# A change to a kernel

A Trainium2 kernel in raw Bass. Each change is traced through the code before it is run; then its result is given, and at the end why.

## The inputs

The reference program's inputs, by name, type and shape:

~~~text
L0_attn_x: float32 [16, 256, 128]
L0_attn_W: float32 [128, 512]
L0_attn_b: float32 [512]
L0_attn_input_bias: float32 [128]
L0_attn_scale: float32 [128]
L0_ffn_rW1: float32 [64, 128]
L0_ffn_rb1: float32 [64]
L0_ffn_ln_g: float32 [64]
L0_ffn_ln_b: float32 [64]
L0_ffn_rW2: float32 [8, 64]
L0_ffn_rb2: float32 [8]
L0_ffn_qW: float32 [8, 128, 128]
L0_ffn_qb: float32 [8, 128]
L0_ffn_kW: float32 [8, 128, 128]
L0_ffn_kb: float32 [8, 128]
L0_ffn_vW: float32 [8, 128, 128]
L0_ffn_vb: float32 [8, 128]
L0_ffn_oW: float32 [8, 128, 128]
L0_ffn_ob: float32 [8, 128]
~~~

## The kernel

This version passes the check below. Parts that the changes do not touch are left out, as marked.

~~~python
import concourse.bass as bass
from concourse import mybir
from contextlib import ExitStack
fp32 = mybir.dt.float32
bf16 = mybir.dt.bfloat16
ALU = mybir.AluOpType
ACT = mybir.ActivationFunctionType
AX = mybir.AxisListType
B, T, D = 16, 256, 128
TILES = B * T // 128
GROUPS = TILES // 4
GT = 4 * 128
NE, H, DH = 8, 16, 8
R = D // 2
PAIRS = H // 2
UNITS = 2 * PAIRS
CAP = 10.0
SCALE = float(DH) ** -0.5
BELOW = -3.0e38
def xlstm_moe_attention(nc, x, W, b4, ib, scale, rW1, rb1, ln_g, ln_b, rW2, rb2,
                        qW, qb, kW, kb, vW, vb, oW, ob, out):
    ctx = ExitStack()
    with ctx:
        def sb(name, shape, dt=fp32):
            return ctx.enter_context(nc.sbuf_tensor(name, shape, dt))
        def ps(name, shape):
            return ctx.enter_context(nc.psum_tensor(name, shape, fp32))
        def sem(name):
            return ctx.enter_context(nc.semaphore(name))
        w_gates = sb("w_gates", [128, 4 * D])
        b_gates = sb("b_gates", [128, 4])
        b_in = sb("b_in", [128, 1])
        b_ti = sb("b_ti", [128, 1])
        b_no = sb("b_no", [128, 1])
        scale_bc = sb("scale_bc", [128, D])
        rw1 = sb("rw1", [128, R])
        rw2 = sb("rw2", [2 * R, 2 * NE])
        rb1_bc = sb("rb1_bc", [128, R])
        lng_bc = sb("lng_bc", [128, R])
        lnb_bc = sb("lnb_bc", [128, R])
        rb2_bc = sb("rb2_bc", [128, NE])
# ... lines 42 to 45 left out
        q_b = sb("q_b", [128, PAIRS])
        k_b = sb("k_b", [128, PAIRS])
        v_b = sb("v_b", [128, H * NE * DH])
        ob_w = sb("ob_w", [NE, D])
# ... lines 50 to 56 left out
        xs = sb("xs", [128, TILES * D])
# ... lines 58 to 69 left out
        g_z = sb("g_z", [128, T])
# ... lines 71 to 73 left out
        s_f = sb("s_f", [128, T])
        s_i = sb("s_i", [128, T])
        i_z = sb("i_z", [128, T])
        run_n = sb("run_n", [128, T])
        run_c = sb("run_c", [128, T])
# ... lines 79 to 105 left out
        oh = sb("oh", [128, 4 * NE])
        diff = sb("diff", [128, 2])
        ediff = sb("ediff", [128, 2])
        gsum = sb("gsum", [128, 2])
        g_e = sb("g_e", [128, 2 * 2 * NE])
        oh_w = sb("oh_w", [128, 4 * 128])
        g_w = sb("g_w", [128, 2 * 128])
# ... lines 113 to 125 left out
        ps_t = [ps(f"ps_t{i}", [128, 512]) for i in range(2)]
        ps_v = ps("ps_v", [128, 512])
        ps_m = ps("ps_m", [128, 512])
        names = """x_in w_in w_small zero ident_ready consts b_ready tail_zero
        stats1 mv1_ready ve1_ready rs1_ready xn_ready xn_ps xnT_ready fi_ps r_ready a_ready fi_ready oz_ps oz_ready
        i_ready ea_ready ln_ready f_ready m_ready df_sum df_ready di_ready sf_ready si_ready iz_ready n_ready c_ready
        ne_ready dn_ready rdn_ready h_ready
# ... lines 133 to 142 left out
        def seq(tab, g, per):
            return tab[:, bass.ds(g * per, per)]
        def bc(ap, n):
            return ap.rearrange("p (a o) -> p a o", o=1).to_broadcast([ap.shape[0], ap.shape[1], n])
        def tile2(ap):
            return ap.rearrange("p (a b) -> p a b", a=2)
        def over_tiles(ap):
# ... lines 150 to 152 left out
        @block.sync
        def _(sp):
            xv = x.rearrange("b (h p) d -> p (b h) d", p=128)
            for c in range(4):
                sp.dma_start(xs[:, c * 1024:(c + 1) * 1024].rearrange("p (a d) -> p a d", a=8),
                             xv[:, c * 8:(c + 1) * 8, :]).then_inc(s["x_in"], 16)
            sp.dma_start(q_w[:, :], qW).then_inc(s["w_in"], 16)
            sp.dma_start(k_w[:, :], kW).then_inc(s["w_in"], 16)
            sp.dma_start(v_w[:, :], vW).then_inc(s["w_in"], 16)
            sp.dma_start(o_w[:, :], oW).then_inc(s["w_in"], 16)
            sp.dma_start(v_b[:, :], vb.to_broadcast([128, H * NE * DH])).then_inc(s["w_in"], 16)
            yv = out.rearrange("b (h p) d -> p (b h) d", p=128)
            with sp.Fori(0, B) as b:
                sp.wait_ge(s["y_ready"], b + 2)
                sp.dma_start(yv[:, bass.ds(2 * b, 2), :], tile2(seq(xs, b, 2 * D))).then_inc(s["y_out"], 16)
            sp.wait_ge(s["y_out"], 16 * B)
        @block.gpsimd
        def _(pool):
            pool.sem_inc(s["osum_ready"], 1)
            pool.memset(ident[:, :], 0.0).then_inc(s["zero"], 1)
            pool.wait_ge(s["zero"], 1)
            pool.affine_select(out=ident[:, :], in_=ident[:, :], compare_op=ALU.not_equal, fill=1.0, base=0,
                               pattern=[[-1, 128]], channel_multiplier=1).then_inc(s["ident_ready"], 1)
            pool.memset(mhalf[:, :], -0.5).then_inc(s["consts"], 1)
            pool.memset(cap[:, :], CAP).then_inc(s["consts"], 1)
            for e in range(NE):
                pool.memset(rev[:, e:e + 1], float(NE - e)).then_inc(s["consts"], 1)
# ... lines 180 to 182 left out
            def rsqrt(dst, src, given, done, q):
                pool.wait_ge(s[given], q + 1)
                pool.tensor_tensor(dst[:, :], src[:, :], mhalf[:, :], ALU.pow).then_inc(s[done], 1)
            def xlstm(sl, q):
                if sl == 2:
                    rsqrt(rs1, ve1, "ve1_ready", "rs1_ready", q)
                if sl == 6:
                    pool.wait_ge(s["fi_ready"], q + 1)
                    pool.tensor_tensor(g_i[:, :], g_i[:, :], cap[:, :].to_broadcast([128, T]), ALU.mult).then_inc(s["i_ready"], 1)
                if sl == 9:
                    pool.wait_ge(s["m_ready"], q + 1)
                    pool.tensor_tensor(d_f[:, :], g_r[:, :], run_m[:, 0:T], ALU.add).then_inc(s["df_sum"], 1)
                    pool.tensor_tensor(d_i[:, :], g_i[:, :], run_m[:, 1:T + 1], ALU.subtract).then_inc(s["di_ready"], 1)
                    pool.wait_ge(s["df_sum"], q + 1)
                    pool.tensor_tensor(d_f[:, :], d_f[:, :], run_m[:, 1:T + 1], ALU.subtract).then_inc(s["df_ready"], 1)
                if sl == 11:
                    pool.wait_ge(s["si_ready"], q + 1)
                    pool.tensor_tensor(i_z[:, :], s_i[:, :], g_z[:, :], ALU.mult).then_inc(s["iz_ready"], 1)
            def routing(sl, q):
                if sl == 2:
                    rsqrt(rms, ms, "ms_ready", "rms_ready", q)
                if sl == 4:
                    rsqrt(rs2, ve2, "ve2_ready", "rs2_ready", q)
                if sl == 7:
                    rsqrt(rs3, ve3, "ve3_ready", "rs3_ready", q)
                if sl == 8:
                    pool.wait_ge(s["hrn_ready"], 2 * q + 2)
                    pool.tensor_tensor(tile2(hr_g[:, :]), tile2(hr_n[:, :]), over_tiles(lng_bc[:, :]), ALU.mult).then_inc(s["hrg_ready"], 1)
                    pool.wait_ge(s["hrg_ready"], q + 1)
                    pool.tensor_tensor(tile2(hr_b[:, :]), tile2(hr_g[:, :]), over_tiles(lnb_bc[:, :]), ALU.add).then_inc(s["hrb_ready"], 1)
            def scaled(b, u):
                n = UNITS * b + u
# ... lines 215 to 219 left out
            def summed(b, p):
# ... lines 221 to 224 left out
                pool.tensor_tensor(o_sum[:, p * T:(p + 1) * T], o_m[:, 0:T], o_m[:, T:2 * T],
                                   ALU.add).then_inc(s["osum_ready"], 1)
            def attention(b, q2, q1):
                last = q2 is None
                for sl in range(2, UNITS + 2):
                    if sl > 2 and sl % 2 == 0:
                        summed(b, (sl - 4) // 2)
                    if sl - 1 < UNITS:
                        scaled(b, sl - 1)
                    elif not last:
                        scaled(b + 1, sl - 1 - UNITS)
                    if q2 is not None:
                        routing(sl, q2)
                    if q1 is not None:
                        xlstm(sl, q1)
                summed(b, PAIRS - 1)
            pool.wait_ge(s["w_small"], 16 * NSMALL)
            for sl in range(2, UNITS + 2):
                xlstm(sl, 0)
            for sl in range(2, UNITS + 2):
                routing(sl, 0)
                xlstm(sl, 1)
            scaled(0, 0)
# ... lines 248 to 251 left out
        @block.scalar
        def _(act):
            act.sem_inc(s["pT_ready"], 2)
            act.wait_ge(s["tail_zero"], 1)
            small = [(w_gates[:, :], W), (b_gates[:, :], b4), (b_in[:, :], ib),
                     (scale_bc[:, :], scale.to_broadcast([128, D])), (rw1[:, :], rW1),
                     (rw2[0:R, 0:NE], rW2), (rw2[R:2 * R, NE:2 * NE], rW2),
                     (rb1_bc[:, :], rb1.to_broadcast([128, R])), (lng_bc[:, :], ln_g.to_broadcast([128, R])),
                     (lnb_bc[:, :], ln_b.to_broadcast([128, R])), (rb2_bc[:, :], rb2.to_broadcast([128, NE])),
                     (q_b[:, :], qb), (k_b[:, :], kb), (ob_w[:, :], ob)]
            assert len(small) == NSMALL
            for dst, src in small:
                act.dma_start(dst, src).then_inc(s["w_small"], 16)
            act.wait_ge(s["w_small"], 16 * NSMALL)
            act.activation(b_ti[:, :], b_in[:, :], ACT.Identity, bias=b_gates[:, 0:1]).then_inc(s["b_ready"], 1)
            act.wait_ge(s["b_ready"], 1)
            act.mul(b_ti[:, :], b_ti[:, :], 1.0 / CAP).then_inc(s["b_ready"], 1)
            act.mul(b_no[:, :], b_gates[:, 2:3], -1.0).then_inc(s["b_ready"], 1)
            act.mul(k_b[:, :], k_b[:, :], SCALE).then_inc(s["b_ready"], 1)
            act.wait_ge(s["b_ready"], 4)
            def xlstm_psum(sl, q):
                if sl == 4:
                    act.wait_ge(s["xn_ps"], q + 1)
                    act.activation(x_nT[:, :], ps_m[:, 0:T], ACT.Copy).then_inc(s["xnT_ready"], 1)
                if sl == 5:
                    act.wait_ge(s["fi_ps"], q + 1)
                    act.activation(g_r[:, :], ps_m[:, 0:T], ACT.Relu, bias=b_gates[:, 1:2])
                    act.activation(g_a[:, :], ps_m[:, 0:T], ACT.Abs, bias=b_gates[:, 1:2]).then_inc(s["a_ready"], 1)
                    act.activation(g_i[:, :], ps_m[:, T:2 * T], ACT.Tanh, bias=b_ti[:, 0:1],
                                   scale=1.0 / CAP).then_inc(s["fi_ready"], 1)
                if sl == 8:
                    act.wait_ge(s["oz_ps"], q + 1)
                    act.activation(g_o[:, :], ps_m[:, 0:T], ACT.Exp, bias=b_no[:, 0:1], scale=-1.0)
                    act.activation(g_z[:, :], ps_m[:, T:2 * T], ACT.Tanh, bias=b_gates[:, 3:4]).then_inc(s["oz_ready"], 1)
            def xlstm_log(sl, q):
                if sl == 7:
                    act.wait_ge(s["ea_ready"], q + 1)
                    act.activation(g_a[:, :], g_a[:, :], ACT.Ln, bias=1.0).then_inc(s["ln_ready"], 1)
            def xlstm_exp(sl, q):
                if sl == 6:
                    act.wait_ge(s["a_ready"], q + 1)
                    act.activation(g_a[:, :], g_a[:, :], ACT.Exp, scale=-1.0).then_inc(s["ea_ready"], 1)
                if sl == 10:
                    act.wait_ge(s["di_ready"], q + 1)
                    act.activation(s_i[:, :], d_i[:, :], ACT.Exp).then_inc(s["si_ready"], 1)
                    act.wait_ge(s["df_ready"], q + 1)
                    act.activation(s_f[:, :], d_f[:, :], ACT.Exp).then_inc(s["sf_ready"], 1)
            def xlstm(sl, q):
                xlstm_psum(sl, q)
                xlstm_log(sl, q)
                xlstm_exp(sl, q)
            def routing(sl, q):
                if sl == 2:
                    act.wait_ge(s["h_ps"], q + 1)
                    for j in range(2):
                        act.activation(sq[:, j * 128:(j + 1) * 128], ps_m[:, j * 128:(j + 1) * 128], ACT.Square,
                                       accum_out=ssq[:, j:j + 1]).then_inc(s["ssq_ready"], 1)
                    act.activation(h_tok[:, :], ps_m[:, 0:T], ACT.Copy).then_inc(s["htok_ready"], 1)
                if sl == 6:
                    act.wait_ge(s["xn2_ps"], q + 1)
                    act.activation(x_hT[:, :], ps_m[:, 0:T], ACT.Copy).then_inc(s["xhT_ready"], 1)
                if sl == 9:
                    act.wait_ge(s["hrT_ps"], q + 1)
                    act.activation(hr_T[:, :], ps_m[:, 0:128], ACT.Relu).then_inc(s["hrT_ready"], 1)
                if sl == 13:
                    act.wait_ge(s["diff_ready"], q + 1)
                    act.activation(ediff[:, :], diff[:, :], ACT.Exp).then_inc(s["ediff_ready"], 1)
                if sl == 15:
                    act.wait_ge(s["gT_ps"], q + 1)
                    act.activation(g_T[:, :], ps_m[0:NE, 0:T], ACT.Copy).then_inc(s["gT_ready"], 1)
                if sl == 14:
                    if later(q):
                        act.wait_ge(s["v_ps"], PAIRS * q)
                    act.activation(x_cur[:, :], x_hT[:, :], ACT.Copy).then_inc(s["xcur_ready"], 1)
            def exps(b, u):
                n = UNITS * b + u
                act.wait_ge(s["negmax_ready"], n + 1)
                for c in range(4):
                    act.activation(prob[u % 4][:, c * T:(c + 1) * T], ps_s[u % 2][:, c * T:(c + 1) * T], ACT.Exp,
                                   bias=negmax[:, (u % 4) * 4 + c:(u % 4) * 4 + c + 1],
                                   accum_out=den[:, (u % 4) * 4 + c:(u % 4) * 4 + c + 1]).then_inc(s["probs_ready"], 1)
            def to_sbuf(b, u, h):
                n = UNITS * b + u
                act.wait_ge(s["pT_ps"], 2 * n + 1 + h)
                act.activation(probT[u % 2][:, h * 512:(h + 1) * 512], ps_t[h][:, :], ACT.Copy).then_inc(s["pT_ready"], 1)
            def attention(b, q2, q1):
                for sl in range(2, UNITS + 2):
                    to_sbuf(b, sl - 2, 0)
                    if q2 is not None:
                        routing(sl, q2)
                    if q1 is not None:
                        xlstm_psum(sl, q1)
                    to_sbuf(b, sl - 2, 1)
                    if q1 is not None:
                        xlstm_log(sl, q1)
                    if sl < UNITS:
                        exps(b, sl)
                    elif q2 is not None:
                        exps(b + 1, sl - UNITS)
                    if q1 is not None:
                        xlstm_exp(sl, q1)
            for sl in range(2, UNITS + 2):
                xlstm(sl, 0)
            for sl in range(2, UNITS + 2):
                routing(sl, 0)
                xlstm(sl, 1)
            exps(0, 0)
# ... lines 359 to 364 left out
        def _(dve):
            dve.sem_inc(s["y_ready"], 1)
            dve.sem_inc(s["om_ready"], 1)
            dve.memset(rw2[:, :], 0.0).then_inc(s["tail_zero"], 1)
            def moments(st, mv, ve, src, width, n_stats, n_mv, n_ve, q):
                for j in range(2):
# ... lines 371 to 377 left out
            def x_tiles(q):
                return [xs[:, bass.ds(q * 2 * D + j * D, D)] for j in range(2)]
            def xlstm(sl, q):
                if sl == 2:
                    moments(st1, mv1, ve1, x_tiles(q), D, "stats1", "mv1_ready", "ve1_ready", q)
                if sl == 3:
                    dve.wait_ge(s["rs1_ready"], q + 1)
                    for j in range(2):
                        dve.tensor_scalar(x_n[:, j * D:(j + 1) * D], x_tiles(q)[j], mv1[:, 2 * j:2 * j + 1],
                                          rs1[:, j:j + 1], ALU.subtract, ALU.mult).then_inc(s["xn_ready"], 1)
                if sl == 8:
                    dve.wait_ge(s["ln_ready"], q + 1)
                    dve.scalar_tensor_tensor(g_r[:, :], g_r[:, :], -1.0, g_a[:, :], ALU.mult,
                                             ALU.subtract).then_inc(s["f_ready"], 1)
                    dve.wait_ge(s["i_ready"], q + 1)
                    dve.wait_ge(s["f_ready"], q + 1)
                    dve.tensor_tensor_scan(run_m[:, 1:T + 1], g_r[:, :], g_i[:, :], 0.0, ALU.add,
                                           ALU.max).then_inc(s["m_ready"], 1)
                if sl == 11:
                    dve.wait_ge(s["sf_ready"], q + 1)
                    dve.tensor_tensor_scan(run_n[:, :], s_f[:, :], s_i[:, :], 0.0, ALU.mult, ALU.add).then_inc(s["n_ready"], 1)
                if sl == 12:
                    dve.wait_ge(s["n_ready"], q + 1)
                    dve.tensor_scalar(run_n[:, :], run_n[:, :], 1e-6, None, ALU.add).then_inc(s["ne_ready"], 1)
                    dve.wait_ge(s["iz_ready"], q + 1)
                    dve.tensor_tensor_scan(run_c[:, :], s_f[:, :], i_z[:, :], 0.0, ALU.mult, ALU.add).then_inc(s["c_ready"], 1)
                    dve.wait_ge(s["ne_ready"], q + 1)
                    dve.wait_ge(s["oz_ready"], q + 1)
                    dve.scalar_tensor_tensor(dn[:, :], g_o[:, :], 1.0, run_n[:, :], ALU.add, ALU.mult).then_inc(s["dn_ready"], 1)
                if 13 <= sl < 17:
                    k = sl - 13
                    if k == 0:
                        dve.wait_ge(s["dn_ready"], q + 1)
                    dve.reciprocal(rdn[:, k * 64:(k + 1) * 64], dn[:, k * 64:(k + 1) * 64]).then_inc(s["rdn_ready"], 1)
                if sl == 17:
                    dve.wait_ge(s["c_ready"], q + 1)
                    dve.wait_ge(s["rdn_ready"], 4 * q + 4)
                    dve.tensor_tensor(hid[:, :], run_c[:, :], rdn[:, :], ALU.mult).then_inc(s["h_ready"], 1)
            steps = [0]
            def choose(rank, q):
                def step(ins):
                    steps[0] += 1
                    ins.then_inc(s["top"], 1)
                    dve.wait_ge(s["top"], TOP_STEPS * q + steps[0])
                lg3, eq3 = tile2(lg[:, :]), tile2(eq[:, :])
                o = tile2(oh[:, rank * 2 * NE:(rank + 1) * 2 * NE])
# ... lines 424 to 429 left out
                step(dve.tensor_tensor(o, eq3, bc(hit[:, :], NE), ALU.is_equal))
                if rank == 0:
                    step(dve.scalar_tensor_tensor(lg3, o, BELOW, lg3, ALU.mult, ALU.add))
            def gates(q):
                def step(ins):
                    steps[0] += 1
                    ins.then_inc(s["top"], 1)
                    dve.wait_ge(s["top"], TOP_STEPS * q + steps[0])
                steps[0] = 11
                g = [gate[:, bass.ds(r * TILES + 2 * q, 2)] for r in range(2)]
                dve.wait_ge(s["ediff_ready"], q + 1)
                step(dve.tensor_scalar(gsum[:, :], ediff[:, :], 1.0, None, ALU.add))
                step(dve.reciprocal(gsum[:, :], gsum[:, :]))
                dve.tensor_scalar(g[0], gsum[:, :], 1.0, None, ALU.mult)
                step(dve.tensor_tensor(g[1], ediff[:, :], gsum[:, :], ALU.mult))
                for r in range(2):
                    step(dve.tensor_tensor(tile2(g_e[:, r * 2 * NE:(r + 1) * 2 * NE]),
                                           tile2(oh[:, r * 2 * NE:(r + 1) * 2 * NE]), bc(g[r], NE), ALU.mult))
                assert steps[0] == TOP_STEPS
                dve.tensor_tensor(tile2(g_w[:, :])[:, :, 0:NE], tile2(g_e[:, 0:2 * NE]), tile2(g_e[:, 2 * NE:4 * NE]),
                                  ALU.add).then_inc(s["gw_ready"], 1)
            def routing(sl, q):
                if sl == 2:
                    dve.wait_ge(s["ssq_ready"], 2 * q + 2)
                    dve.tensor_scalar(ms[:, :], ssq[:, :], 1.0 / D, 1e-8, ALU.mult, ALU.add).then_inc(s["ms_ready"], 1)
                if sl == 3:
                    dve.wait_ge(s["htok_ready"], q + 1)
                    dve.wait_ge(s["rms_ready"], q + 1)
                    for j in range(2):
                        h_j = h_tok[:, j * D:(j + 1) * D]
                        dve.scalar_tensor_tensor(h_j, h_j, rms[:, j:j + 1], scale_bc[:, :], ALU.mult,
                                                 ALU.mult).then_inc(s["h3_ready"], 1)
                    dve.wait_ge(s["h3_ready"], 2 * q + 2)
                    dve.tensor_tensor(seq(xs, q, 2 * D), seq(xs, q, 2 * D), h_tok[:, :], ALU.add).then_inc(s["x1_ready"], 1)
                if sl == 4:
                    dve.wait_ge(s["x1_ready"], q + 1)
                    moments(st2, mv2, ve2, x_tiles(q), D, "stats2", "mv2_ready", "ve2_ready", q)
                if sl == 5:
                    dve.wait_ge(s["rs2_ready"], q + 1)
                    for j in range(2):
                        dve.tensor_scalar(x_n2[:, j * D:(j + 1) * D], x_tiles(q)[j], mv2[:, 2 * j:2 * j + 1],
                                          rs2[:, j:j + 1], ALU.subtract, ALU.mult).then_inc(s["xn2_ready"], 1)
                if sl == 7:
                    dve.wait_ge(s["hr_ps"], q + 1)
                    dve.tensor_tensor(tile2(hr[:, :]), tile2(ps_m[:, 0:2 * R]), over_tiles(rb1_bc[:, :]),
                                      ALU.add).then_inc(s["hr_ready"], 1)
                    dve.wait_ge(s["hr_ready"], q + 1)
                    moments(st3, mv3, ve3, [hr[:, j * R:(j + 1) * R] for j in range(2)], R, "stats3", "mv3_ready", "ve3_ready", q)
                if sl == 8:
# ... lines 479 to 491 left out
                if sl == 12:
                    for c in range(4):
                        src = oh[:, c * NE:(c + 1) * NE].rearrange("p (o e f) -> p o e f", o=1, f=1)
                        dst = oh_w[:, c * 128:(c + 1) * 128].rearrange("p (h e d) -> p h e d", h=2, e=NE)
                        dve.tensor_copy(dst, src.to_broadcast([128, 2, NE, DH])).then_inc(s["ohw_ready"], 1)
                if sl == 13:
                    dve.wait_ge(s["mask_ps"], q + 1)
                    dve.tensor_scalar(seq(mask, q, 2 * T), ps_m[:, :], 1.0, None, ALU.mult).then_inc(s["mask_ready"], 1)
                if sl == 14:
                    gates(q)
                if sl == 16:
                    dve.wait_ge(s["ob_ps"], q + 1)
                    dve.tensor_tensor(seq(xs, q, 2 * D), seq(xs, q, 2 * D), ps_m[:, 0:2 * D], ALU.add).then_inc(s["ob_ready"], 1)
            def qk_evac(b, p):
                n = PAIRS * b + p
                if p == 0:
                    dve.wait_ge(s["mask_ready"], b + 1)
                dve.wait_ge(s["qk_ps"], n + 1)
                qp = ps_m[:, 0:T].rearrange("p (o t) -> p o t", o=1).to_broadcast([128, 2, T])
                dve.scalar_tensor_tensor(tile2(q_m[p % 2][:, :]), qp, q_b[:, p:p + 1], tile2(seq(mask, b, 2 * T)),
                                         ALU.add, ALU.mult).then_inc(s["q_ready"], 1)
                dve.tensor_scalar(k_m[p % 2][:, :], ps_m[:, T:2 * T], SCALE, k_b[:, p:p + 1],
                                  ALU.mult, ALU.add).then_inc(s["k_ready"], 1)
            def v_evac(b, p):
                n = PAIRS * b + p
                dve.wait_ge(s["v_ps"], n + 1)
                dve.tensor_tensor(tile2(v_m[p % 4][:, :]), tile2(ps_m[:, 0:2 * 128]),
                                  over_tiles(v_b[:, p * 128:(p + 1) * 128]), ALU.add).then_inc(s["v_ready"], 1)
            def maxes(b, u):
                n = UNITS * b + u
                dve.wait_ge(s["scores_ready"], n + 1)
                dve.tensor_reduce(negmax[:, (u % 4) * 4:(u % 4) * 4 + 4],
                                  ps_s[u % 2][:, :].rearrange("p (c k) -> p c k", c=4), AX.X, ALU.max,
                                  negate=True).then_inc(s["negmax_ready"], 1)
# ... lines 526 to 533 left out
            def masked(b, p):
                n = PAIRS * b + p
                dve.wait_ge(s["pv_ps"], 2 * n + 2)
                dve.wait_ge(s["osum_ready"], n + 1)
                dve.tensor_tensor(o_m[:, :], ps_v[:, :], seq(mask, b, 2 * T), ALU.mult).then_inc(s["om_ready"], 1)
            def attention(b, q2, q1):
                last = q2 is None
                for sl in range(2, UNITS + 2):
                    if sl - 1 < UNITS:
                        factors(b, sl - 1)
                    elif not last:
                        factors(b + 1, sl - 1 - UNITS)
                    if q2 is not None:
                        routing(sl, q2)
                    if sl < UNITS:
                        maxes(b, sl)
                    elif not last:
                        maxes(b + 1, sl - UNITS)
                    p = sl // 2 + 1
                    evac = qk_evac if sl % 2 == 0 else v_evac
                    if p < PAIRS:
                        evac(b, p)
                    elif not last:
                        evac(b + 1, p - PAIRS)
                    if sl % 2 == 1:
                        masked(b, (sl - 2) // 2)
                    if q1 is not None:
                        xlstm(sl, q1)
                dve.wait_ge(s["out_ps"], b + 2)
                dve.tensor_tensor(seq(xs, b, 2 * D), ps_m[:, 0:2 * D], seq(xs, b, 2 * D), ALU.add).then_inc(s["y_ready"], 1)
            dve.wait_ge(s["x_in"], 16 * 4)
            dve.wait_ge(s["w_small"], 16 * NSMALL)
            dve.wait_ge(s["consts"], 12)
            for sl in range(2, UNITS + 2):
                xlstm(sl, 0)
            for sl in range(2, UNITS + 2):
                routing(sl, 0)
                xlstm(sl, 1)
            dve.wait_ge(s["w_in"], 16 * 5)
            dve.wait_ge(s["b_ready"], 4)
            qk_evac(0, 0)
            v_evac(0, 0)
            maxes(0, 0)
# ... lines 577 to 585 left out
        def _(pe):
            pe.sem_inc(s["out_ps"], 1)
            pe.wait_ge(s["ident_ready"], 1)
            pe.wait_ge(s["w_small"], 16 * NSMALL)
            def xlstm(sl, q, alone):
                if sl == 4:
                    pe.wait_ge(s["xn_ready"], 2 * q + 2)
                    if alone and q == 1:
                        pe.wait_ge(s["htok_ready"], 1)
                    for j in range(2):
                        last = pe.transpose(ps_m[:, j * 128:(j + 1) * 128], x_n[:, j * 128:(j + 1) * 128], ident[:, :])
                    last.then_inc(s["xn_ps"], 1)
                if sl == 5:
                    pe.wait_ge(s["xnT_ready"], q + 1)
                    pe.matmul(ps_m[:, 0:T], w_gates[:, D:2 * D], x_nT[:, :], start=True, stop=True)
                    pe.matmul(ps_m[:, T:2 * T], w_gates[:, 0:D], x_nT[:, :], start=True, stop=True).then_inc(s["fi_ps"], 1)
                if sl == 8:
                    pe.wait_ge(s["fi_ready"], q + 1)
                    if alone and q == 1:
                        pe.wait_ge(s["hr_ready"], 1)
                    pe.matmul(ps_m[:, 0:T], w_gates[:, 2 * D:3 * D], x_nT[:, :], start=True, stop=True)
                    pe.matmul(ps_m[:, T:2 * T], w_gates[:, 3 * D:4 * D], x_nT[:, :], start=True, stop=True).then_inc(s["oz_ps"], 1)
            def routing(sl, q, alone):
                if sl == 2:
                    pe.wait_ge(s["h_ready"], q + 1)
                    for j in range(2):
                        last = pe.transpose(ps_m[:, j * 128:(j + 1) * 128], hid[:, j * 128:(j + 1) * 128], ident[:, :])
                    last.then_inc(s["h_ps"], 1)
                if sl == 6:
                    pe.wait_ge(s["xn2_ready"], 2 * q + 2)
                    if alone:
                        pe.wait_ge(s["fi_ready"], 2)
                    for j in range(2):
                        last = pe.transpose(ps_m[:, j * 128:(j + 1) * 128], x_n2[:, j * 128:(j + 1) * 128], ident[:, :])
                    last.then_inc(s["xn2_ps"], 1)
                if sl == 7:
                    pe.wait_ge(s["xhT_ready"], q + 1)
                    for j in range(2):
                        last = pe.matmul(ps_m[:, j * R:(j + 1) * R], x_hT[:, j * 128:(j + 1) * 128], rw1[:, :], start=True, stop=True)
                    last.then_inc(s["hr_ps"], 1)
                if sl == 9:
                    pe.wait_ge(s["hrb_ready"], q + 1)
                    if alone:
                        pe.wait_ge(s["oz_ready"], 2)
                    pe.transpose(ps_m[:, 0:128], hr_b[:, :], ident[:, :]).then_inc(s["hrT_ps"], 1)
                if sl == 10:
                    pe.wait_ge(s["hrT_ready"], q + 1)
                    pe.matmul(ps_m[:, 0:2 * NE], hr_T[:, :], rw2[:, :], start=True, stop=True).then_inc(s["lg_ps"], 1)
                if sl == 13:
                    pe.wait_ge(s["ohw_ready"], 4 * q + 4)
                    for c in range(4):
                        last = pe.transpose(ps_m[:, c * 128:(c + 1) * 128], oh_w[:, c * 128:(c + 1) * 128], ident[:, :])
                    last.then_inc(s["mask_ps"], 1)
                if sl == 15:
                    pe.wait_ge(s["gw_ready"], q + 1)
                    if alone:
                        pe.wait_ge(s["mask_ready"], 1)
                    for j in range(2):
                        last = pe.transpose(ps_m[:, j * 128:(j + 1) * 128], g_w[:, j * 128:(j + 1) * 128], ident[:, :])
                    last.then_inc(s["gT_ps"], 1)
                if sl == 16:
                    pe.wait_ge(s["gT_ready"], q + 1)
                    for j in range(2):
                        last = pe.matmul(ps_m[:, j * D:(j + 1) * D], g_T[:, j * 128:(j + 1) * 128], ob_w[:, :], start=True, stop=True)
                    last.then_inc(s["ob_ps"], 1)
            routing_read = {2: "htok_ready", 6: "xhT_ready", 7: "hr_ready", 9: "hrT_ready", 10: "lg_ready",
                            13: "mask_ready", 15: "gT_ready", 16: "ob_ready"}
            xlstm_read = {4: "xnT_ready", 5: "fi_ready", 8: "oz_ready"}
            def qk_proj(b, p):
                pe.matmul(ps_m[:, 0:T], q_w[:, p * 128:(p + 1) * 128], x_cur[:, :], start=True, stop=True)
                pe.matmul(ps_m[:, T:2 * T], k_w[:, p * 128:(p + 1) * 128], x_cur[:, :], start=True,
                          stop=True).then_inc(s["qk_ps"], 1)
            def v_proj(b, p):
                pe.wait_ge(s["k_ready"], PAIRS * b + p + 1)
                for c in range(2):
                    last = pe.matmul(ps_m[:, c * 128:(c + 1) * 128], x_cur[:, c * 128:(c + 1) * 128],
# ... lines 662 to 710 left out
            def attention(b, q2, q1):
                last = q2 is None
                for sl in range(2, UNITS + 2):
                    p = sl // 2 + 1
                    n = PAIRS * b + p
                    routes, runs = q2 is not None and sl in routing_read, q1 is not None and sl in xlstm_read
                    to_keys(b, sl - 2)
                    if sl == 2:
                        pe.wait_ge(s["y_ready"], b + 1)
                    elif routes or runs or (sl % 2 == 0 and (p <= PAIRS or not last)):
                        pe.wait_ge(s["v_ready" if sl % 2 == 0 else "k_ready"], n if sl % 2 == 0 else n + 1)
                    if routes:
                        routing(sl, q2, False)
                    if runs:
                        xlstm(sl, q1, False)
                    if sl < UNITS:
                        scores(b, sl)
                    elif not last:
                        scores(b + 1, sl - UNITS)
                    if routes:
                        pe.wait_ge(s[routing_read[sl]], q2 + 1)
                    if runs:
                        pe.wait_ge(s[xlstm_read[sl]], q1 + 1)
                    proj = qk_proj if sl % 2 == 0 else v_proj
                    if p < PAIRS:
                        proj(b, p)
                    elif not last:
                        if sl == UNITS - 2:
                            pe.wait_ge(s["xcur_ready"], q2 + 1)
                        proj(b + 1, p - PAIRS)
                    values(b, sl - 2)
                if not last:
                    pe.wait_ge(s["v_ready"], PAIRS * (b + 1) + 2)
                project(b)
            for sl in range(2, UNITS + 2):
                xlstm(sl, 0, True)
            for sl in range(2, UNITS + 2):
                if sl == 2:
                    pe.wait_ge(s["oz_ready"], 1)
                routing(sl, 0, True)
                xlstm(sl, 1, True)
            pe.wait_ge(s["w_in"], 16 * 5)
            pe.wait_ge(s["xcur_ready"], 1)
            pe.wait_ge(s["ob_ready"], 1)
            qk_proj(0, 0)
            v_proj(0, 0)
# ... lines 757 to 763 left out
                attention(b, b + 1, b + 2)
            attention(B - 2, B - 1, None)
            attention(B - 1, None, None)
NSMALL = 14
TOP_STEPS = 16
def kernel(**inputs):
    import numpy as np
# ... lines 771 to 789 left out
    args = [nc.dram_tensor("in_" + k, v.shape, mybir.dt.from_np(v.dtype), kind="ExternalInput").ap()
            for k, v in arrays.items()]
    out = nc.dram_tensor("out_0", (B, T, D), fp32, kind="ExternalOutput").ap()
# ... lines 793 to 796 left out
~~~

## The check

Each version is built for the chip and then run in the instruction-level simulator with its race detector on. The run must end, and the outputs must be finite and agree with the reference within bounds. A version can fail by a data race, a semaphore race, a deadlock, NaN or inf, wrong values, a read of memory that it has not written, or a refusal by the build. The simulator fills memory that was never written with NaN and refuses most reads of bytes that still belong to an earlier tile. The race detector takes semaphore waits and drains, with what follows from them, as order. Queue order serves between TensorE's matmuls and transposes, except in the row-tile case below; on another engine it does not order a compute instruction's write after an earlier compute instruction's read, whatever the distance. It also counts as data races, when nothing orders them, two engines on one PSUM bank and 32-partition quadrant, reads included; two matmuls from different row tiles of one tiling mode into one bank and quadrant; and two Pool instructions in which different Q7 cores both read or both write the same 16 partitions, the cores being counted from each operand's start partition. A wait on an engine's compute instruction covers its earlier compute instructions. Most reads of SBUF or PSUM bytes last written under another tensor's name are refused, padding included.

## Change 1, to the kernel above

~~~diff
--- before.py
+++ after.py
@@ -126,7 +126,7 @@
         ps_t = [ps(f"ps_t{i}", [128, 512]) for i in range(2)]
         ps_v = ps("ps_v", [128, 512])
         ps_m = ps("ps_m", [128, 512])
-        names = """x_in w_in w_small zero ident_ready consts b_ready tail_zero
+        names = """x_in x_first w_in w_first w_small kb_ready zero ident_ready consts b_ready tail_zero
         stats1 mv1_ready ve1_ready rs1_ready xn_ready xn_ps xnT_ready fi_ps r_ready a_ready fi_ready oz_ps oz_ready
         i_ready ea_ready ln_ready f_ready m_ready df_sum df_ready di_ready sf_ready si_ready iz_ready n_ready c_ready
         ne_ready dn_ready rdn_ready h_ready
@@ -153,14 +153,24 @@
         @block.sync
         def _(sp):
             xv = x.rearrange("b (h p) d -> p (b h) d", p=128)
-            for c in range(4):
-                sp.dma_start(xs[:, c * 1024:(c + 1) * 1024].rearrange("p (a d) -> p a d", a=8),
-                             xv[:, c * 8:(c + 1) * 8, :]).then_inc(s["x_in"], 16)
+            sp.dma_start(xs[:, 0:4 * D].rearrange("p (a d) -> p a d", a=4), xv[:, 0:4, :]).then_inc(s["x_first"], 16)
+            small = [(scale_bc[:, :], scale.to_broadcast([128, D])), (rw1[:, :], rW1),
+                     (rb1_bc[:, :], rb1.to_broadcast([128, R])), (lng_bc[:, :], ln_g.to_broadcast([128, R])),
+                     (lnb_bc[:, :], ln_b.to_broadcast([128, R])), (rb2_bc[:, :], rb2.to_broadcast([128, NE])),
+                     (q_b[:, :], qb), (k_b[:, :], kb), (ob_w[:, :], ob)]
+            assert len(small) + 2 == NSMALL
+            for dst, src in small:
+                sp.dma_start(dst, src).then_inc(s["w_small"], 16)
+            sp.wait_ge(s["tail_zero"], 1)
+            sp.dma_start(rw2[0:R, 0:NE], rW2).then_inc(s["w_small"], 16)
+            sp.dma_start(rw2[R:2 * R, NE:2 * NE], rW2).then_inc(s["w_small"], 16)
             sp.dma_start(q_w[:, :], qW).then_inc(s["w_in"], 16)
             sp.dma_start(k_w[:, :], kW).then_inc(s["w_in"], 16)
             sp.dma_start(v_w[:, :], vW).then_inc(s["w_in"], 16)
+            sp.dma_start(v_b[:, :], vb.to_broadcast([128, H * NE * DH])).then_inc(s["w_in"], 16)
             sp.dma_start(o_w[:, :], oW).then_inc(s["w_in"], 16)
-            sp.dma_start(v_b[:, :], vb.to_broadcast([128, H * NE * DH])).then_inc(s["w_in"], 16)
+            sp.dma_start(xs[:, 4 * D:16 * D].rearrange("p (a d) -> p a d", a=12), xv[:, 4:16, :]).then_inc(s["x_in"], 16)
+            sp.dma_start(xs[:, 16 * D:].rearrange("p (a d) -> p a d", a=TILES - 16), xv[:, 16:, :]).then_inc(s["x_in"], 16)
             yv = out.rearrange("b (h p) d -> p (b h) d", p=128)
             with sp.Fori(0, B) as b:
                 sp.wait_ge(s["y_ready"], b + 2)
@@ -195,7 +205,7 @@
                     pool.tensor_tensor(d_i[:, :], g_i[:, :], run_m[:, 1:T + 1], ALU.subtract).then_inc(s["di_ready"], 1)
                     pool.wait_ge(s["df_sum"], q + 1)
                     pool.tensor_tensor(d_f[:, :], d_f[:, :], run_m[:, 1:T + 1], ALU.subtract).then_inc(s["df_ready"], 1)
-                if sl == 11:
+                if sl == 12:
                     pool.wait_ge(s["si_ready"], q + 1)
                     pool.tensor_tensor(i_z[:, :], s_i[:, :], g_z[:, :], ALU.mult).then_inc(s["iz_ready"], 1)
             def routing(sl, q):
@@ -238,9 +248,9 @@
                     if q1 is not None:
                         xlstm(sl, q1)
                 summed(b, PAIRS - 1)
-            pool.wait_ge(s["w_small"], 16 * NSMALL)
             for sl in range(2, UNITS + 2):
                 xlstm(sl, 0)
+            pool.wait_ge(s["w_small"], 16 * NSMALL)
             for sl in range(2, UNITS + 2):
                 routing(sl, 0)
                 xlstm(sl, 1)
@@ -252,23 +262,15 @@
         @block.scalar
         def _(act):
             act.sem_inc(s["pT_ready"], 2)
-            act.wait_ge(s["tail_zero"], 1)
-            small = [(w_gates[:, :], W), (b_gates[:, :], b4), (b_in[:, :], ib),
-                     (scale_bc[:, :], scale.to_broadcast([128, D])), (rw1[:, :], rW1),
-                     (rw2[0:R, 0:NE], rW2), (rw2[R:2 * R, NE:2 * NE], rW2),
-                     (rb1_bc[:, :], rb1.to_broadcast([128, R])), (lng_bc[:, :], ln_g.to_broadcast([128, R])),
-                     (lnb_bc[:, :], ln_b.to_broadcast([128, R])), (rb2_bc[:, :], rb2.to_broadcast([128, NE])),
-                     (q_b[:, :], qb), (k_b[:, :], kb), (ob_w[:, :], ob)]
-            assert len(small) == NSMALL
-            for dst, src in small:
-                act.dma_start(dst, src).then_inc(s["w_small"], 16)
-            act.wait_ge(s["w_small"], 16 * NSMALL)
+            act.dma_start(w_gates[:, :], W).then_inc(s["w_first"], 16)
+            act.dma_start(b_gates[:, :], b4).then_inc(s["w_first"], 16)
+            act.dma_start(b_in[:, :], ib).then_inc(s["w_first"], 16)
+            act.wait_ge(s["w_first"], 16 * 3)
             act.activation(b_ti[:, :], b_in[:, :], ACT.Identity, bias=b_gates[:, 0:1]).then_inc(s["b_ready"], 1)
             act.wait_ge(s["b_ready"], 1)
             act.mul(b_ti[:, :], b_ti[:, :], 1.0 / CAP).then_inc(s["b_ready"], 1)
             act.mul(b_no[:, :], b_gates[:, 2:3], -1.0).then_inc(s["b_ready"], 1)
-            act.mul(k_b[:, :], k_b[:, :], SCALE).then_inc(s["b_ready"], 1)
-            act.wait_ge(s["b_ready"], 4)
+            act.wait_ge(s["b_ready"], 3)
             def xlstm_psum(sl, q):
                 if sl == 4:
                     act.wait_ge(s["xn_ps"], q + 1)
@@ -279,15 +281,14 @@
                     act.activation(g_a[:, :], ps_m[:, 0:T], ACT.Abs, bias=b_gates[:, 1:2]).then_inc(s["a_ready"], 1)
                     act.activation(g_i[:, :], ps_m[:, T:2 * T], ACT.Tanh, bias=b_ti[:, 0:1],
                                    scale=1.0 / CAP).then_inc(s["fi_ready"], 1)
-                if sl == 8:
+                if sl == 11:
                     act.wait_ge(s["oz_ps"], q + 1)
                     act.activation(g_o[:, :], ps_m[:, 0:T], ACT.Exp, bias=b_no[:, 0:1], scale=-1.0)
                     act.activation(g_z[:, :], ps_m[:, T:2 * T], ACT.Tanh, bias=b_gates[:, 3:4]).then_inc(s["oz_ready"], 1)
-            def xlstm_log(sl, q):
+            def xlstm_sbuf(sl, q):
                 if sl == 7:
                     act.wait_ge(s["ea_ready"], q + 1)
                     act.activation(g_a[:, :], g_a[:, :], ACT.Ln, bias=1.0).then_inc(s["ln_ready"], 1)
-            def xlstm_exp(sl, q):
                 if sl == 6:
                     act.wait_ge(s["a_ready"], q + 1)
                     act.activation(g_a[:, :], g_a[:, :], ACT.Exp, scale=-1.0).then_inc(s["ea_ready"], 1)
@@ -298,8 +299,7 @@
                     act.activation(s_f[:, :], d_f[:, :], ACT.Exp).then_inc(s["sf_ready"], 1)
             def xlstm(sl, q):
                 xlstm_psum(sl, q)
-                xlstm_log(sl, q)
-                xlstm_exp(sl, q)
+                xlstm_sbuf(sl, q)
             def routing(sl, q):
                 if sl == 2:
                     act.wait_ge(s["h_ps"], q + 1)
@@ -313,10 +313,10 @@
                 if sl == 9:
                     act.wait_ge(s["hrT_ps"], q + 1)
                     act.activation(hr_T[:, :], ps_m[:, 0:128], ACT.Relu).then_inc(s["hrT_ready"], 1)
-                if sl == 13:
+                if sl == 12:
                     act.wait_ge(s["diff_ready"], q + 1)
                     act.activation(ediff[:, :], diff[:, :], ACT.Exp).then_inc(s["ediff_ready"], 1)
-                if sl == 15:
+                if sl == 16:
                     act.wait_ge(s["gT_ps"], q + 1)
                     act.activation(g_T[:, :], ps_m[0:NE, 0:T], ACT.Copy).then_inc(s["gT_ready"], 1)
                 if sl == 14:
@@ -343,15 +343,15 @@
                         xlstm_psum(sl, q1)
                     to_sbuf(b, sl - 2, 1)
                     if q1 is not None:
-                        xlstm_log(sl, q1)
+                        xlstm_sbuf(sl, q1)
                     if sl < UNITS:
                         exps(b, sl)
                     elif q2 is not None:
                         exps(b + 1, sl - UNITS)
-                    if q1 is not None:
-                        xlstm_exp(sl, q1)
             for sl in range(2, UNITS + 2):
                 xlstm(sl, 0)
+            act.wait_ge(s["w_small"], 16 * NSMALL)
+            act.mul(k_b[:, :], k_b[:, :], SCALE).then_inc(s["kb_ready"], 1)
             for sl in range(2, UNITS + 2):
                 routing(sl, 0)
                 xlstm(sl, 1)
@@ -399,11 +399,12 @@
                 if sl == 12:
                     dve.wait_ge(s["n_ready"], q + 1)
                     dve.tensor_scalar(run_n[:, :], run_n[:, :], 1e-6, None, ALU.add).then_inc(s["ne_ready"], 1)
-                    dve.wait_ge(s["iz_ready"], q + 1)
-                    dve.tensor_tensor_scan(run_c[:, :], s_f[:, :], i_z[:, :], 0.0, ALU.mult, ALU.add).then_inc(s["c_ready"], 1)
                     dve.wait_ge(s["ne_ready"], q + 1)
                     dve.wait_ge(s["oz_ready"], q + 1)
                     dve.scalar_tensor_tensor(dn[:, :], g_o[:, :], 1.0, run_n[:, :], ALU.add, ALU.mult).then_inc(s["dn_ready"], 1)
+                if sl == 14:
+                    dve.wait_ge(s["iz_ready"], q + 1)
+                    dve.tensor_tensor_scan(run_c[:, :], s_f[:, :], i_z[:, :], 0.0, ALU.mult, ALU.add).then_inc(s["c_ready"], 1)
                 if 13 <= sl < 17:
                     k = sl - 13
                     if k == 0:
@@ -430,24 +431,26 @@
                 step(dve.tensor_tensor(o, eq3, bc(hit[:, :], NE), ALU.is_equal))
                 if rank == 0:
                     step(dve.scalar_tensor_tensor(lg3, o, BELOW, lg3, ALU.mult, ALU.add))
-            def gates(q):
+            def gates(part, q):
                 def step(ins):
                     steps[0] += 1
                     ins.then_inc(s["top"], 1)
                     dve.wait_ge(s["top"], TOP_STEPS * q + steps[0])
-                steps[0] = 11
+                steps[0] = 11 if part == 0 else 14
                 g = [gate[:, bass.ds(r * TILES + 2 * q, 2)] for r in range(2)]
-                dve.wait_ge(s["ediff_ready"], q + 1)
-                step(dve.tensor_scalar(gsum[:, :], ediff[:, :], 1.0, None, ALU.add))
-                step(dve.reciprocal(gsum[:, :], gsum[:, :]))
-                dve.tensor_scalar(g[0], gsum[:, :], 1.0, None, ALU.mult)
-                step(dve.tensor_tensor(g[1], ediff[:, :], gsum[:, :], ALU.mult))
-                for r in range(2):
-                    step(dve.tensor_tensor(tile2(g_e[:, r * 2 * NE:(r + 1) * 2 * NE]),
-                                           tile2(oh[:, r * 2 * NE:(r + 1) * 2 * NE]), bc(g[r], NE), ALU.mult))
-                assert steps[0] == TOP_STEPS
-                dve.tensor_tensor(tile2(g_w[:, :])[:, :, 0:NE], tile2(g_e[:, 0:2 * NE]), tile2(g_e[:, 2 * NE:4 * NE]),
-                                  ALU.add).then_inc(s["gw_ready"], 1)
+                if part == 0:
+                    dve.wait_ge(s["ediff_ready"], q + 1)
+                    step(dve.tensor_scalar(gsum[:, :], ediff[:, :], 1.0, None, ALU.add))
+                    step(dve.reciprocal(gsum[:, :], gsum[:, :]))
+                    dve.tensor_scalar(g[0], gsum[:, :], 1.0, None, ALU.mult)
+                    step(dve.tensor_tensor(g[1], ediff[:, :], gsum[:, :], ALU.mult))
+                else:
+                    for r in range(2):
+                        step(dve.tensor_tensor(tile2(g_e[:, r * 2 * NE:(r + 1) * 2 * NE]),
+                                               tile2(oh[:, r * 2 * NE:(r + 1) * 2 * NE]), bc(g[r], NE), ALU.mult))
+                    assert steps[0] == TOP_STEPS
+                    dve.tensor_tensor(tile2(g_w[:, :])[:, :, 0:NE], tile2(g_e[:, 0:2 * NE]), tile2(g_e[:, 2 * NE:4 * NE]),
+                                      ALU.add).then_inc(s["gw_ready"], 1)
             def routing(sl, q):
                 if sl == 2:
                     dve.wait_ge(s["ssq_ready"], 2 * q + 2)
@@ -459,9 +462,9 @@
                         h_j = h_tok[:, j * D:(j + 1) * D]
                         dve.scalar_tensor_tensor(h_j, h_j, rms[:, j:j + 1], scale_bc[:, :], ALU.mult,
                                                  ALU.mult).then_inc(s["h3_ready"], 1)
+                if sl == 4:
                     dve.wait_ge(s["h3_ready"], 2 * q + 2)
                     dve.tensor_tensor(seq(xs, q, 2 * D), seq(xs, q, 2 * D), h_tok[:, :], ALU.add).then_inc(s["x1_ready"], 1)
-                if sl == 4:
                     dve.wait_ge(s["x1_ready"], q + 1)
                     moments(st2, mv2, ve2, x_tiles(q), D, "stats2", "mv2_ready", "ve2_ready", q)
                 if sl == 5:
@@ -498,8 +501,10 @@
                     dve.wait_ge(s["mask_ps"], q + 1)
                     dve.tensor_scalar(seq(mask, q, 2 * T), ps_m[:, :], 1.0, None, ALU.mult).then_inc(s["mask_ready"], 1)
                 if sl == 14:
-                    gates(q)
-                if sl == 16:
+                    gates(0, q)
+                if sl == 15:
+                    gates(1, q)
+                if sl == 17:
                     dve.wait_ge(s["ob_ps"], q + 1)
                     dve.tensor_tensor(seq(xs, q, 2 * D), seq(xs, q, 2 * D), ps_m[:, 0:2 * D], ALU.add).then_inc(s["ob_ready"], 1)
             def qk_evac(b, p):
@@ -545,32 +550,37 @@
                         factors(b + 1, sl - 1 - UNITS)
                     if q2 is not None:
                         routing(sl, q2)
+                    if q1 is not None and sl == 3:
+                        xlstm(sl, q1)
+                    p = sl // 2 + 1
+                    evac = qk_evac if sl % 2 == 0 else v_evac
+                    if sl == UNITS + 1 and not last:
+                        evac(b + 1, p - PAIRS)
                     if sl < UNITS:
                         maxes(b, sl)
                     elif not last:
                         maxes(b + 1, sl - UNITS)
-                    p = sl // 2 + 1
-                    evac = qk_evac if sl % 2 == 0 else v_evac
                     if p < PAIRS:
                         evac(b, p)
-                    elif not last:
+                    elif not last and sl != UNITS + 1:
                         evac(b + 1, p - PAIRS)
                     if sl % 2 == 1:
                         masked(b, (sl - 2) // 2)
-                    if q1 is not None:
+                    if q1 is not None and sl != 3:
                         xlstm(sl, q1)
                 dve.wait_ge(s["out_ps"], b + 2)
                 dve.tensor_tensor(seq(xs, b, 2 * D), ps_m[:, 0:2 * D], seq(xs, b, 2 * D), ALU.add).then_inc(s["y_ready"], 1)
-            dve.wait_ge(s["x_in"], 16 * 4)
-            dve.wait_ge(s["w_small"], 16 * NSMALL)
+            dve.wait_ge(s["x_first"], 16)
             dve.wait_ge(s["consts"], 12)
             for sl in range(2, UNITS + 2):
                 xlstm(sl, 0)
+            dve.wait_ge(s["w_small"], 16 * NSMALL)
             for sl in range(2, UNITS + 2):
                 routing(sl, 0)
                 xlstm(sl, 1)
+            dve.wait_ge(s["x_in"], 16 * 2)
             dve.wait_ge(s["w_in"], 16 * 5)
-            dve.wait_ge(s["b_ready"], 4)
+            dve.wait_ge(s["kb_ready"], 1)
             qk_evac(0, 0)
             v_evac(0, 0)
             maxes(0, 0)
@@ -586,7 +596,7 @@
         def _(pe):
             pe.sem_inc(s["out_ps"], 1)
             pe.wait_ge(s["ident_ready"], 1)
-            pe.wait_ge(s["w_small"], 16 * NSMALL)
+            pe.wait_ge(s["w_first"], 16 * 3)
             def xlstm(sl, q, alone):
                 if sl == 4:
                     pe.wait_ge(s["xn_ready"], 2 * q + 2)
@@ -599,10 +609,10 @@
                     pe.wait_ge(s["xnT_ready"], q + 1)
                     pe.matmul(ps_m[:, 0:T], w_gates[:, D:2 * D], x_nT[:, :], start=True, stop=True)
                     pe.matmul(ps_m[:, T:2 * T], w_gates[:, 0:D], x_nT[:, :], start=True, stop=True).then_inc(s["fi_ps"], 1)
-                if sl == 8:
+                if sl == 11:
                     pe.wait_ge(s["fi_ready"], q + 1)
                     if alone and q == 1:
-                        pe.wait_ge(s["hr_ready"], 1)
+                        pe.wait_ge(s["lg_ready"], 1)
                     pe.matmul(ps_m[:, 0:T], w_gates[:, 2 * D:3 * D], x_nT[:, :], start=True, stop=True)
                     pe.matmul(ps_m[:, T:2 * T], w_gates[:, 3 * D:4 * D], x_nT[:, :], start=True, stop=True).then_inc(s["oz_ps"], 1)
             def routing(sl, q, alone):
@@ -625,32 +635,32 @@
                     last.then_inc(s["hr_ps"], 1)
                 if sl == 9:
                     pe.wait_ge(s["hrb_ready"], q + 1)
-                    if alone:
-                        pe.wait_ge(s["oz_ready"], 2)
                     pe.transpose(ps_m[:, 0:128], hr_b[:, :], ident[:, :]).then_inc(s["hrT_ps"], 1)
                 if sl == 10:
                     pe.wait_ge(s["hrT_ready"], q + 1)
                     pe.matmul(ps_m[:, 0:2 * NE], hr_T[:, :], rw2[:, :], start=True, stop=True).then_inc(s["lg_ps"], 1)
                 if sl == 13:
                     pe.wait_ge(s["ohw_ready"], 4 * q + 4)
+                    if alone:
+                        pe.wait_ge(s["oz_ready"], 2)
                     for c in range(4):
                         last = pe.transpose(ps_m[:, c * 128:(c + 1) * 128], oh_w[:, c * 128:(c + 1) * 128], ident[:, :])
                     last.then_inc(s["mask_ps"], 1)
-                if sl == 15:
+                if sl == 16:
                     pe.wait_ge(s["gw_ready"], q + 1)
                     if alone:
                         pe.wait_ge(s["mask_ready"], 1)
                     for j in range(2):
                         last = pe.transpose(ps_m[:, j * 128:(j + 1) * 128], g_w[:, j * 128:(j + 1) * 128], ident[:, :])
                     last.then_inc(s["gT_ps"], 1)
-                if sl == 16:
+                if sl == 17:
                     pe.wait_ge(s["gT_ready"], q + 1)
                     for j in range(2):
                         last = pe.matmul(ps_m[:, j * D:(j + 1) * D], g_T[:, j * 128:(j + 1) * 128], ob_w[:, :], start=True, stop=True)
                     last.then_inc(s["ob_ps"], 1)
             routing_read = {2: "htok_ready", 6: "xhT_ready", 7: "hr_ready", 9: "hrT_ready", 10: "lg_ready",
-                            13: "mask_ready", 15: "gT_ready", 16: "ob_ready"}
-            xlstm_read = {4: "xnT_ready", 5: "fi_ready", 8: "oz_ready"}
+                            13: "mask_ready", 16: "gT_ready", 17: "ob_ready"}
+            xlstm_read = {4: "xnT_ready", 5: "fi_ready", 11: "oz_ready"}
             def qk_proj(b, p):
                 pe.matmul(ps_m[:, 0:T], q_w[:, p * 128:(p + 1) * 128], x_cur[:, :], start=True, stop=True)
                 pe.matmul(ps_m[:, T:2 * T], k_w[:, p * 128:(p + 1) * 128], x_cur[:, :], start=True,
@@ -744,6 +754,7 @@
                 project(b)
             for sl in range(2, UNITS + 2):
                 xlstm(sl, 0, True)
+            pe.wait_ge(s["w_small"], 16 * NSMALL)
             for sl in range(2, UNITS + 2):
                 if sl == 2:
                     pe.wait_ge(s["oz_ready"], 1)
@@ -764,7 +775,7 @@
                 attention(b, b + 1, b + 2)
             attention(B - 2, B - 1, None)
             attention(B - 1, None, None)
-NSMALL = 14
+NSMALL = 11
 TOP_STEPS = 16
 def kernel(**inputs):
     import numpy as np
~~~

### Trace

1. The hunks in order.
- Names: adds `x_first`, `w_first`, `kb_ready`.
- `sp`: x splits into 4 + 12 + 16 tiles (`x_first`, `x_in`). Nine small loads and two `rw2` loads go on `w_small`, five loads on `w_in`.
- Pool `xlstm`: `i_z` moves from sl 11 to 12. The Pool `w_small` wait moves after `xlstm(sl, 0)`.
- `act` head: three loads on `w_first`; the `k_b` scaling leaves the head.
- ACT `xlstm_psum`: `g_o`, `g_z` move from sl 8 to 11. `xlstm_log` and `xlstm_exp` merge into `xlstm_sbuf`.
- ACT `routing`: `ediff` 13 to 12, `g_T` 15 to 16. `k_b` is scaled after the first xlstm loop, on `kb_ready`.
- DVE: the `run_c` scan moves from 12 to 14; `gates` splits over 14 and 15; the `x1` add moves to 4; the `ob` add moves to 17; `attention` reorders `xlstm` at 3 and `evac` at 17; the head waits change.
- PE: the oz matmuls move to 11 and wait `lg_ready`; the `oz_ready` wait moves from 9 to 13; g_w transposes go to 16 and ob matmuls to 17; the read tables and head waits change.
- `NSMALL` 14 to 11.

2. Loads. `small` in `sp` has scale_bc, rw1, rb1_bc, lng_bc, lnb_bc, rb2_bc, q_b, k_b, ob_w: 9, and 9 + 2 = 11 = NSMALL. The waits for 16 * 11 = 176 need every one of these loads in full, as the Trainium skill's DMA page requires of a completion count. `w_first` gets 48 and is awaited at 48; `w_in` gets 80 and is awaited at 80; `x_in` gets 32 and is awaited at `16 * 2`. `rw2` loads follow `sp.wait_ge(s["tail_zero"], 1)`, which the DVE memset meets before any DVE wait. This closes.

3. x before first read. `x_first` covers xs tiles 0 to 3. Prologue `x_tiles(0)` reads tiles 0, 1 and `x_tiles(1)` reads 2, 3. `routing(sl, 0)` rewrites tiles 0, 1 only. Tiles 4 and up are first read by `xlstm` with q1 = 2 in attention, after the DVE's `x_in` wait. Closed.

4. Biases. ACT waits `w_first` 48, makes `b_ti`, waits `b_ready` 1, then has two more increments and waits 3: 1 + 2 = 3. `k_b` is scaled after `w_small` 176, and DVE waits `kb_ready` 1 before `qk_evac(0, 0)`. Pool's `xlstm` at q = 0 reads only its own constants and xlstm buffers, so the later Pool `w_small` wait is enough. PE reads `w_gates` after 48. Closed.

5. PSUM bank `ps_m`, prologue, second loop. PE order is: h transposes (after `oz_ready` 1), xn (after `htok_ready` 1), fi (after `xnT_ready` 2), xn2 (after `fi_ready` 2), hr (after `xhT_ready` 1), hrT at 9 (after `hrb_ready` 1), lg (after `hrT_ready` 1), oz at 11 (after `lg_ready` 1), mask at 13 (after `oz_ready` 2), gT at 16 (after `mask_ready` 1), ob (after `gT_ready` 1).
 Does dropping the `oz_ready` wait at 9 leave a reader alive? The last reader before 9 is the DVE `hr` add; `hrb_ready` comes from Pool's use of `hr_n`, and `rsqrt(rs3, ...)` follows moments, which follow `hr_ready`. The ACT reads of fi ended at `fi_ready` 2. Closed. The producer of `lg_ready` is in lines left out; its name is already a reader mark in `routing_read`.

6. Now `g_z`, whose writer moved. ACT writes it with
 `act.activation(g_z[:, :], ps_m[:, T:2 * T], ACT.Tanh, ...).then_inc(s["oz_ready"], 1)` at sl 11. Pool reads it with
 `pool.wait_ge(s["si_ready"], q + 1)` and `pool.tensor_tensor(i_z[:, :], s_i[:, :], g_z[:, :], ALU.mult)` at sl 12.
 Which wait orders that read after that write? Pool never waits `oz_ready` in the printed xlstm. `si_ready` comes from ACT at sl 10: `act.activation(s_i[:, :], d_i[:, :], ACT.Exp).then_inc(s["si_ready"], 1)`. Before the change, `g_z` was written at sl 8, earlier on ACT than `s_i`, so a wait on `s_i` covered it. Now the ACT order is s_i (10), s_f (10), g_o (11), g_z (11): the increment precedes the write it used to cover. Slot numbers on different engines are only program positions, so in the prologue moving the Pool read to 12 orders nothing.

7. Run q = 0 by hand. `m_ready` reaches 1; Pool runs the `d_f` add, `d_i` (`di_ready` 1), waits `df_sum` 1, runs the second `d_f` (`df_ready` 1), then waits `si_ready` 1. ACT meets `di_ready` 1, runs `s_i`, increments `si_ready` to 1, waits `df_ready` 1, runs `s_f`, and only then enters sl 11: `oz_ps` 1, `g_o`, `g_z`. At `si_ready` = 1 Pool is free to read `g_z` while ACT still has `s_f` and `g_o` ahead.
 Can a chain through DVE help? DVE's `dn` waits `oz_ready` at 12, but Pool takes no wait on DVE between `m_ready` and `i_z`; `m_ready` comes before `s_i`. PE's `oz_ps` gates ACT, not Pool. In the q = 0 loop no routing call stands between Pool's sl 9 and sl 12. The read and the write of `g_z` (128 x 256 fp32 in SBUF) are unordered. At q = 0 the read also tends to come before any write, so it would meet NaN fill; the missing order is the root and holds on every schedule.

8. Other trips. At q = 1 in the prologue and q1 = b + 2 in attention the same two waits apply. In attention ACT does `xlstm_psum` before `xlstm_sbuf`, but at sl 11 against sl 10, so the order is the same: `s_i` first. Pool's intervening `summed` and partly hidden `scaled` stand there; the first prologue trip needs neither.
 The reverse direction, ACT's next `g_z` write against Pool's previous read: ACT passes `di_ready` q + 2 first, a Pool instruction after that `i_z`, and the wait covers earlier ones. That side is ordered.

9. `run_c` at DVE sl 14 waits `iz_ready` and reads `s_f`, already awaited at 11 by `sf_ready`; `hid` at 17 waits `c_ready`. `dn` at 12 waits `oz_ready`, so `g_o` is safe. ACT's next `s_f` write comes after `m_ready` of the next q, which DVE raises after that scan. Only `g_z` lost its cover.

10. `gates`: part 0 starts at 11 and takes three steps to 14; part 1 starts at 14 and takes two to 16 = TOP_STEPS. `g[0]`, unstepped, precedes the awaited `g[1]` step, which covers it. `ediff` at ACT 12 waits `diff_ready`, whose DVE line is left out, so that placement cannot be checked.

11. Attention at sl 17: PE needs `k_ready` 8b + 10, from `qk_evac(b + 1, 1)` at DVE 16; routing waits `gT_ready`, from ACT 16; then `ob_ready`, from DVE's routing 17; then `v_proj(b + 1, 1)`. DVE's `evac` stands after its `ob` add. No cycle appears in the printed lines.

12. Weighing. The loads, counts, `ps_m` order and gate split close. The certain fault is the Pool read of `g_z` with only `si_ready` behind it, met already at q = 0 and present on every schedule. NaN from the unwritten `g_z` is a consequence that depends on timing. The forecast is a data race on `g_z` between Pool's multiply and ACT's Tanh.

Verdict before the run: it fails with a data race (chance of passing: 3 in 100).

### Result

The version read memory that it had not written, or went out of bounds.

~~~text
RuntimeError: Attempt to read data for sbuf tensor g_z (id: 46) accessed memory that's uninitialized
~~~

## Trying a fix

Steps 6 and 7 found it: g_z, tensor id 46 in the message, is read by Pool's i_z multiply behind si_ready alone, which no longer covers ACT's Tanh at slot 11. A direct oz_ready wait on Pool supplies the order and keeps every moved slot.

~~~diff
--- before.py
+++ after.py
@@ -207,4 +207,5 @@
                     pool.tensor_tensor(d_f[:, :], d_f[:, :], run_m[:, 1:T + 1], ALU.subtract).then_inc(s["df_ready"], 1)
                 if sl == 12:
+                    pool.wait_ge(s["oz_ready"], q + 1)
                     pool.wait_ge(s["si_ready"], q + 1)
                     pool.tensor_tensor(i_z[:, :], s_i[:, :], g_z[:, :], ALU.mult).then_inc(s["iz_ready"], 1)
~~~

The oz_ready increment sits on the g_z Tanh, once per sequence, so q + 1 orders the multiply after its write. The new wait could close a cycle, but ACT and PE at slot 11 appear to need only Pool work before this point, and DVE already waits the same count at slot 12. Left-out lines could still hide a second fault behind the uninitialized read, such as diff_ready against the earlier ediff slot. Chance of passing: 88 in 100.

The patched version passed the check.

The patched version passed, so the run shows no further fault in the build or the simulator; it was not run on a chip. The patch cures the fault: the `oz_ready` wait puts the Tanh's write before Pool's multiply. The kept `si_ready` wait is now redundant and adds no order, since `s_i` is earlier on ACT. The moved slots all stay.

## Why change 1 failed

The rule that decides the case comes from the check's text: a wait on an engine's compute instruction covers its earlier compute instructions, and so not its later ones. Before the change, the Tanh that writes `g_z` came at sl 8 on ACT, ahead of `s_i` at sl 10, so the wait on `s_i` covered both operands.

A chip would be harmed. The Trainium skill's architecture page says engines synchronize only through semaphores and calls unsynced concurrent access a real hazard; Pool could multiply by stale or arbitrary `g_z`.

The trace in hindsight. Steps 6 and 7 found the missing order. Step 12 chose the wrong label: "NaN from the unwritten `g_z` is a consequence that depends on timing", with a data race forecast. Step 7 had already written that at q = 0 the read "tends to come before any write". Step 12 assumed without checking that a race would be reported before the unwritten read. The printed code showed that at the first `si_ready` ACT still owed `s_f`, a wait on `oz_ps`, `g_o` and `g_z`, and that no earlier trip had filled `g_z`. The check's text lists a read of unwritten memory as a failure in its own right, so a first-trip read that comes before the first write points to that.

To carry over. When a producer is moved later on its engine's queue, find each consumer whose wait names another instruction of that queue and check that this instruction still comes after the producer, or that another chain of waits gives the order. If the consumer's first trip comes before the first write in the simulator's run, expect an unwritten read rather than a race report.
